# A change to a kernel

A Trainium2 kernel in raw Bass. Each change is traced through the code before it is run; then its result is given, and at the end why.

## The kernel

This version passes the check below. Parts that the changes do not touch are left out, as marked.

~~~python
import numpy as np
from contextlib import ExitStack
import concourse.bass as bass
from concourse import mybir
ALU = mybir.AluOpType
ACT = mybir.ActivationFunctionType
AX = mybir.AxisListType
F32 = mybir.dt.float32
F32R = mybir.dt.float32r
BF16 = mybir.dt.bfloat16
P = 128
BATCH, SEQ, D = 64, 64, 128
TOK = BATCH * SEQ
# ... lines 14 to 16 left out
GB = 4
GTOK = GB * SEQ
GROUPS = TOK // GTOK
LAGS = 8
# ... lines 21 to 29 left out
CHUNKS = (ROUTED[0] + -(-SHARED // P), ROUTED[1])
CW = (3 * P, 2 * P)
# ... lines 32 to 34 left out
FTOK = 512
FGROUPS = TOK // FTOK
C_ID, C_JM, C_HM, C_COS, C_SIN, C_BAND, C_TRI, C_END = 0, 128, 130, 134, 198, 262, 326, 390
# ... lines 38 to 55 left out
def spread_rows():
    row = np.arange(P)
    sel0 = (row % STRIP_E)[:, None] == (np.arange(STRIP_E * I0) // I0)[None, :]
    sel1 = (np.arange(2 * E1) % E1)[:, None] == (np.arange(E1 * P) // P)[None, :]
    return sel0.astype(np.float32), sel1.astype(np.float32)
def build(nc, A, out):
    x_dram = A["x"].rearrange("b s d -> (b s) d").rearrange("(t p) d -> p t d", p=P)
    out_dram = out.rearrange("b s d -> (b s) d").rearrange("(t p) d -> p t d", p=P)
    with ExitStack() as ctx:
        def sb(name, shape, dt=F32):
            return ctx.enter_context(nc.sbuf_tensor(name, shape, dt))
        def sem(name):
            return ctx.enter_context(nc.semaphore(name))
        bank = [ctx.enter_context(nc.psum_tensor(f"bank{i}", [P, 512], F32)) for i in range(8)]
        score = bank[0:4]
        w0, w1, w2, w3 = bank[4:8]
        x = sb("x", [P, TOK])
        xn2T = sb("xn2T", [P, TOK])
        rwT = sb("rwT", [P, TOK], F32R)
        cst = sb("cst", [P, C_END])
# ... lines 76 to 78 left out
        weights = sb("weights", [P, CHUNKS[0] * CW[0]])
        sel = sb("sel", [P, STRIP_E * I0], F32R)
        sel1 = sel[0:2 * E1, 0:E1 * P]
        gates = sb("gates", [P, 4])
# ... lines 83 to 95 left out
        with nc.sbuf_tensor("arena", [P, 6144], F32) as arena:
            pass
        ctxT = arena[:, 0:1024].rearrange("p (u b c s) -> p u b c s", u=2, b=GB, c=2)
# ... lines 99 to 106 left out
        xnT = arena[:, 1024:1536].rearrange("p (u n) -> p u n", u=2)
        rope = arena[:, 1536:2560].rearrange("p (u n) -> p u n", u=4)
        kr = sb("kr", [P, GTOK])
        km = arena[:, 2560:4608].rearrange("p (u b h s) -> p u b h s", u=2, b=GB, h=4)
        qT = arena[:, 4608:5120].rearrange("p (u n) -> p u n", u=2)
# ... lines 112 to 116 left out
        on = arena[:, 5120:5632].rearrange("p (u t e) -> p u t e", u=2, t=2)
        aT = sb("aT", [P, GTOK])
        xb = sb("xb", [P, 2, GTOK])
# ... lines 120 to 130 left out
        gsum = sb("gsum", [P, 16])
        cmp = sb("cmp", [P, 2, P])
        rank = sb("rank", [P, 16])
        masked = sb("masked", [P, 2 * E0])
        top8 = sb("top8", [P, 2, 8])
        rest = sb("rest", [P, 2 * E0])
        wsel = sb("wsel", [P, 2 * E0])
# ... lines 138 to 144 stand in the diff
            names = (
                "weights", "tanh", "prep",
                "stats", "varp", "rstd", "xn", "xt", "xt_copied", "kp", "k_read", "k_roped", "k_masked",
                "qp", "q_read", "q_done", "vp", "v_masked", "v_done",
                "scores", "max_done", "shifted", "probs", "pt", "pt_copied", "op", "rden", "o_done",
                "at", "at_copied", "xb", "y", "resid", "stats2", "varp2", "rstd2", "xn2", "x2t", "x2t_copied",
                "x2_kept", "lg", "lg_read", "route_v", "route_p", "p2v", "v2p", "rt", "rt_copied", "a2v", "v2a", "chain",
                "x_hi", "x_lo", "w_hi", "w_lo", "gate", "up", "spread", "act", "prod", "hid", "h_hi", "h_lo", "down",
                "y_copied", "yt", "x_done")
            S = {name: sem(f"{name}{L}") for name in names}
            S["ctx"] = [sem(f"ctx_loaded{L}_{i}") for i in range(2)]
# ... lines 156 to 158 left out
        layers = [layer_semaphores(0), layer_semaphores(1)]
        block = ctx.enter_context(nc.Block())
        def first(value, n):
            return isinstance(value, int) and value == n
        held = {}
        def hold(eng, semaphore, value):
            eng.wait_ge(semaphore, value)
            if not isinstance(value, int):
                n = held.setdefault((eng.engine, semaphore.name), len(held))
                if eng.engine == mybir.EngineType.Pool:
                    eng.tensor_tensor(idle[:, n:n + 1], mhalf[:, 0:1], mhalf[:, 1:2], ALU.add)
                else:
                    eng.tensor_copy(idle[:, n:n + 1], cst[:, 0:1])
        def slots(eng, step):
            def has_group(j):
                return [0 <= j - lag < GROUPS for lag in range(LAGS)]
            for j in range(LAGS):
                step(j, j % 2, *has_group(j))
            with eng.Fori(0, (GROUPS - LAGS) // 2) as i:
                for h in range(2):
                    step(i * 2 + LAGS + h, h, *has_group(LAGS))
            for j in range(GROUPS, GROUPS + LAGS - 1):
                step(j, j % 2, *has_group(j))
        def pairs(eng, group):
            group(0, 0)
            with eng.Fori(0, (FGROUPS - 2) // 2) as i:
                group(i * 2 + 1, 1)
                group(i * 2 + 2, 0)
            group(FGROUPS - 1, 1)
# ... lines 188 to 198 stand in the diff
                sp.dma_start(wv[:], A[pre + "wv"]).then_inc(S["weights"], 16)
                sp.dma_start(wo[:], A[pre + "wo"]).then_inc(S["weights"], 16)
                r = A[pre + "router"]
                sp.dma_start(wr[:, 0:r.shape[1]], r).then_inc(S["weights"], 16)
                sp.dma_start(brow[:, 0, :], A[pre + "bo"].rearrange("(a n) -> a n", a=1).to_broadcast([P, P])).then_inc(S["weights"], 16)
                if L == 0:
                    sp.dma_start(brow[:, 1, 0:E0], A["L0_ffn_gate_bias"].rearrange("(a n) -> a n", a=1).to_broadcast([P, E0])).then_inc(S["weights"], 16)
                else:
# ... lines 207 to 220 stand in the diff
                sp.dma_start(b2[h * E1:(h + 1) * E1, :], A["L1_ffn_b2"]).then_inc(s_ffw, 16)
# ... lines 222 to 228 stand in the diff
            def attention(L):
                S = layers[L]
                pe.wait_ge(s_setup, 3)
                pe.wait_ge(S["weights"], N_SMALL[L])
                if L:
                    pe.wait_ge(layers[0]["x_done"], FGROUPS)
                def step(j, par, n, f, m, v, b, c, r, k):
                    F, M, V, B, C, K = j - 1, j - 2, j - 3, j - 4, j - 5, j - 7
                    odd = 1 - par
                    def peeled(*js):
                        return isinstance(j, int) and j in js
                    def scores(u, half):
# ... lines 241 to 243 left out
                        if half == 0 and not first(M, 0):
                            pe.wait_ge(S["probs"], M * 4 + (u - 3))
                        rows = slice(32 * u, 32 * u + 32)
                        for bb in range(half * 2, half * 2 + 2):
                            out = score[u][bb % 2 * SEQ:(bb % 2 + 1) * SEQ, half * 256:(half + 1) * 256]
                            mm = pe.matmul(out, qT[rows, par, bb * SEQ:(bb + 1) * SEQ], km[rows, par, bb, :, :],
                                           start=half == 0, stop=False, skip_group_check=True)
                        if L == 0 and half:
                            mm = pe.matmul(score[u][:, :], idb[:], band[:].unsqueeze(1).to_broadcast([P, 8, 64]),
# ... lines 253 to 255 left out
                    def shift(u):
                        pe.wait_ge(S["max_done"], M * 4 + (u + 1))
                        pe.matmul(score[u][:, :], idr[:], nmax[:, u, :].unsqueeze(2).to_broadcast([P, 8, 64]),
# ... lines 259 to 269 left out
                    def values(u):
# ... lines 271 to 274 left out
                        if not (u == 0 and first(V, 0)):
                            pe.wait_ge(S["o_done"], V * 4 + u)
                        for pair in range(4):
                            h = u * 4 + pair % 2 * 2
                            for b2 in range(2):
                                mm = pe.matmul(w[b2 * SEQ:(b2 + 1) * SEQ, pair * 2 * VW:(pair + 1) * 2 * VW],
                                               work2[:, u % 2, pair * P + b2 * SEQ:pair * P + (b2 + 1) * SEQ],
                                               vm[:, odd, pair // 2 * 2 + b2, h:h + 2, :], start=True, stop=True,
                                               skip_group_check=True)
                        mm.then_inc(S["op"], 1)
                    def turn_x():
                        pe.wait_ge(S["xn"], F + 1)
                        if not v and not first(F, 0):
                            pe.wait_ge(S["q_read"], F)
                        for t in range(2):
                            mm = pe.transpose(w0[:, t * P:(t + 1) * P], xn[:, odd, t, :], ident)
                        mm.then_inc(S["xt"], 1)
                    def project(n, w, rhs, done):
                        for h in range(2 - L):
                            mm = pe.matmul(w[:, h * GTOK:(h + 1) * GTOK], wq[:, n, h * P:(h + 1) * P], rhs,
# ... lines 295 to 301 stand in the diff
                        pe.wait_ge(S["k_read"], F + 1)
                        project(0, w0, xnT[:, odd, :], S["qp"])
                    def project_v():
                        if c:
                            pe.wait_ge(S["lg_read"], C + 1)
                        elif b:
                            pe.wait_ge(S["resid"], B + 1)
                        elif not first(F, 0):
                            pe.wait_ge(S["v_masked"], F)
                        for bb in range(GB):
                            mm = pe.matmul(w1[:, bb * P:(bb + 1) * P], ctxT[:, odd, bb, :, :], wv[:], start=True, stop=True)
                        mm.then_inc(S["vp"], 1)
                    def back_attn():
                        pe.wait_ge(S["o_done"], B * 4 + 4)
                        if peeled(GROUPS + 2, GROUPS + 3):
# ... lines 317 to 319 left out
                        for t in range(2):
                            mm = pe.transpose(w1[:, t * P:(t + 1) * P], on[:, par, t, :], ident)
                        mm.then_inc(S["at"], 1)
                    def back_out():
                        pe.wait_ge(S["at_copied"], B + 1)
# ... lines 325 to 327 left out
                    def back_turn():
                        pe.wait_ge(S["xn2"], C + 1)
                        if b:
                            pe.wait_ge(S["resid"], B + 1)
# ... lines 332 to 342 left out
                    def back_weights():
                        E = (E0, E1)[L]
                        pe.wait_ge(S["route_v"], K + 1)
                        if f:
                            pe.wait_ge(S["q_read"], F + 1)
# ... lines 348 to 351 left out
                        mm.then_inc(S["rt"], 1)
# ... lines 353 to 357 left out
                    if v: values(0); turn(1)
# ... lines 359 to 364 left out
                    if v: values(1); turn(2)
# ... lines 366 to 368 left out
                    if v: values(2)
# ... lines 370 to 374 left out
                    if v: values(3)
# ... lines 376 to 379 left out
            def mixture(L):
                S = layers[L]
                chunks, routed, lag = CHUNKS[L], ROUTED[L], DLAG[L]
                pe.wait_ge(s_ffw, (2 * 16, 6 * 16)[L])
                pe.wait_ge(s_sel, 16 * (L + 1))
                pe.wait_ge(S["x2_kept"], GROUPS)
                pe.wait_ge(S["rt_copied"], GROUPS)
                pe.wait_ge(S["x2t_copied"], GROUPS)
                pe.wait_ge(S["o_done"], GROUPS * 4)
# ... lines 389 to 395 left out
                def down(g, c, ring):
                    pe.wait_ge(S["h_lo"], g * chunks + (c + 1))
                    if c == 0:
                        if not first(g, 0):
# ... lines 400 to 406 left out
                def turn_back(g):
                    pe.wait_ge(S["y_copied"], g + 1)
                    if not first(g, 0):
                        pe.wait_ge(S["x_done"], g)
                    for t in range(4):
                        mm = pe.transpose(bank[7][:, t * P:(t + 1) * P], ysb[:, t * P:(t + 1) * P], cst[:, C_ID:C_ID + P])
                    mm.then_inc(S["yt"], 1)
                def group(g, u):
                    k0 = g * chunks
                    x_parts = [xin[:, u, a, :] for a in range(2)]
                    for c in range(chunks):
                        used = not first(g, 0) or c >= 2
# ... lines 419 to 421 left out
                        pe.wait_ge(S["w_lo"], k0 + (c + 1))
                        if used:
                            pe.wait_ge(S["act"], k0 + (c - 1))
                        split_product(bank[c % 2][:, :], parts(slot, 0), x_parts, True, True).then_inc(S["gate"], 1)
                        if L == 0:
                            if used:
                                pe.wait_ge(S["prod"], k0 + (c - 1))
                            split_product(bank[2 + c % 2][:, :], parts(slot, 1), x_parts, True, True).then_inc(S["up"], 1)
                        if c < routed:
                            if used:
                                pe.wait_ge(S["hid"], k0 + (c - 1))
# ... lines 433 to 441 left out
                        elif not first(g, 0):
                            down(g - 1, chunks - lag + c, 1 - u)
                        if c == lag + 1 and not first(g, 0):
                            turn_back(g - 1)
                pairs(pe, group)
                for c in range(chunks - lag, chunks):
                    down(FGROUPS - 1, c, 1)
                turn_back(FGROUPS - 1)
            for L in range(2):
                attention(L)
                mixture(L)
        @block.scalar
        def _(act):
# ... lines 455 to 472 stand in the diff
                    def exps(u):
                        act.wait_ge(S["shifted"], M * 4 + (u + 1))
                        act.activation(work[:, u, :], score[u][:, :], ACT.Exp, scale=scale).then_inc(S["probs"], 1)
                    def keep_weights():
                        act.wait_ge(S["rt"], K + 1)
                        act.activation(rwT[0:2 * E, bass.ds(K * GTOK, GTOK)], w0[0:2 * E, 0:GTOK], ACT.Copy).then_inc(S["rt_copied"], 1)
                    def copy_attn():
                        act.wait_ge(S["at"], B + 1)
                        act.activation(aT[:], w1[:, 0:GTOK], ACT.Copy).then_inc(S["at_copied"], 1)
                    def copy_xn():
                        act.wait_ge(S["xt"], F + 1)
                        act.activation(xnT[:, odd, :], w0[:, 0:GTOK], ACT.Copy).then_inc(S["xt_copied"], 1)
                    def copy_xn2():
# ... lines 486 to 488 left out
                        act.activation(ysb[:, 0:GTOK], w1[:, 0:GTOK], ACT.Copy).then_inc(S["x2t_copied"], 1)
                    def mask_keys():
                        if L == 0:
                            act.wait_ge(S["k_roped"], F + 1)
                        else:
                            act.wait_ge(S["kp"], F + 1)
                            if first(F, 0):
                                act.wait_ge(S["prep"], 1)
                        for h in range(4):
                            if L == 0:
                                a = act.activation(km[:, odd, :, h, :], kr[:].rearrange("p (b s) -> p b s", s=SEQ), ACT.Copy,
                                                   scale=cst[:, C_HM + h:C_HM + h + 1])
                            else:
                                a = act.activation(km[:, odd, :, h, :], w0[:, 0:GTOK].rearrange("p (b s) -> p b s", s=SEQ), ACT.Identity,
                                                   bias=bk4[:, h:h + 1], scale=cst[:, C_HM + h:C_HM + h + 1])
                        a.then_inc(S["k_masked"], 1)
                    def read_logits():
                        if L == 1 and not first(C, 0):
                            act.wait_ge(S["p2v"], C)
                        act.wait_ge(S["lg"], C + 1)
                        if L == 0:
                            act.activation(sg[:], w1[:, 0:2 * E0], ACT.Exp, scale=-1.0).then_inc(S["lg_read"], 1)
                        else:
                            act.activation(sg[:, 0:2 * E1], w1[:, 0:2 * E1], ACT.Copy).then_inc(S["lg_read"], 1)
# ... lines 513 to 519 stand in the diff
                    if m: exps(0)
                    if f: copy_xn()
                    if v: copy_turned(2)
                    if m: exps(1)
                    if f and L == 1: mask_keys()
                    if c: copy_xn2()
                    if v: copy_turned(3)
# ... lines 527 to 536 left out
                last = FGROUPS * chunks
                act.wait_ge(s_ffw, (2 * 16, 6 * 16)[L])
                act.wait_ge(S["x2_kept"], GROUPS)
                act.wait_ge(S["rt_copied"], GROUPS)
                act.wait_ge(S["at"], GROUPS)
                act.wait_ge(S["lg"], GROUPS)
                def split_input(g, u):
                    if not (first(g, 0) or first(g, 1)):
                        act.wait_ge(S["down"], (g - 1) * chunks)
                    act.activation(xin[:, u, 0, :], xn2T[:, bass.ds(g * FTOK, FTOK)], ACT.Copy).then_inc(S["x_hi"], 1)
                    act.activation(xin[0:2 * E, u, 2, :], rwT[0:2 * E, bass.ds(g * FTOK, FTOK)].bitcast(F32), ACT.Copy).then_inc(S["x_hi"], 1)
                def split_weights(n, c, slot):
                    if not (isinstance(n, int) and n < RING[L]):
                        act.wait_ge(S["down"], n - (RING[L] - 1))
                    act.activation(wsplits[L][:, slot % RING[L], 0, 0:CW[L]], weights[:, c * CW[L]:(c + 1) * CW[L]],
                                   ACT.Copy).then_inc(S["w_hi"], 1)
                def split_hidden(n, c):
                    act.wait_ge(S["hid"], n + 1)
                    if not (isinstance(n, int) and n < 2):
                        act.wait_ge(S["down"], n - 1)
                    act.activation(hsplit[:, c % 2, 0, :], work2[:, c % 2, :], ACT.Copy).then_inc(S["h_hi"], 1)
                def copy_sum(g):
                    act.wait_ge(S["down"], (g + 1) * chunks)
                    if not first(g, 0):
                        act.wait_ge(S["yt"], g)
                    act.activation(ysb[:], bank[6][:, :], ACT.Copy).then_inc(S["y_copied"], 1)
                def group(g, u):
                    k0 = g * chunks
                    if first(g, 0):
# ... lines 566 to 568 left out
                    for c in range(chunks):
                        if c + AHEAD[L] < chunks or not first(g, FGROUPS - 1):
                            split_weights(k0 + (c + AHEAD[L]), (c + AHEAD[L]) % chunks, u * chunks + c + AHEAD[L])
                        if c == DLAG[L] and not first(g, 0):
                            copy_sum(g - 1)
                        act.wait_ge(S["gate"], k0 + (c + 1))
                        if not first(g, 0) or c >= 2:
                            act.wait_ge(S["hid" if L else "prod"], k0 + (c - 1))
# ... lines 577 to 581 left out
                        if not first(g, 0) or c >= 1:
                            split_hidden(k0 + (c - 1), c - 1)
                        if c == chunks // 2 and not first(g, FGROUPS - 1):
                            split_input(g + 1, 1 - u)
                pairs(act, group)
                split_hidden(last - 1, chunks - 1)
                copy_sum(FGROUPS - 1)
        @block.vector
        def _(dve):
            dve.wait_ge(s_const, 16)
# ... lines 592 to 604 stand in the diff
                                      brow[:, 1, :].rearrange("p (n t d) -> p n t d", t=2, d=HD),
                                      cst[:, C_JM:C_JM + 2].unsqueeze(1).unsqueeze(3).to_broadcast([P, 8, 2, HD]), ALU.mult)
                dve.tensor_scalar(bk4[:], cst[:, C_HM:C_HM + 4], bcol[:, 1:2] if L else 0.0, None, ALU.mult).then_inc(S["prep"], 1)
                def step(j, par, n, f, m, v, b, c, r, k):
# ... lines 609 to 614 stand in the diff
                        hold(dve, S["stats"], j + 1)
                        for t in range(2):
                            a = dve.bn_aggr(mv[:, par, t, :], st[:, par, t, :])
                        a.then_inc(S["varp"], 1)
                    def norm_apply():
                        dve.wait_ge(S["rstd"], j * 2 + 2)
                        for t in range(2):
                            a = dve.tensor_scalar(xn[:, par, t, :], x[:, bass.ds(j * GTOK + t * P, P)],
                                                  mv[:, par, t, 0:1], rs[:, par, t:t + 1], ALU.subtract, ALU.mult)
                        a.then_inc(S["xn"], 1)
                    def max_rows(u):
                        dve.wait_ge(S["scores"], M * 4 + (u + 1))
                        dve.tensor_reduce(nmax[:, u, :], score[u][:].rearrange("p (a k) -> p a k", k=SEQ), AX.X, ALU.max,
                                          negate=True).then_inc(S["max_done"], 1)
                    def outs(u):
# ... lines 630 to 632 left out
                        dve.reciprocal(rden[:, odd, :, :], o[:, :, :, HD]).then_inc(S["rden"], 1)
                        dve.wait_ge(S["rden"], V * 4 + (u + 1))
                        dve.tensor_tensor(on[:, odd, :, 32 * u:32 * u + 32].rearrange("p t (h d) -> p t h d", d=HD),
                                          o[:, :, :, 0:HD], rden[:, odd, :, :].unsqueeze(3).to_broadcast([P, 2, 4, HD]),
                                          ALU.mult).then_inc(S["o_done"], 1)
                    def rotate(n, w, ready, read):
                        dve.wait_ge(ready, F + 1)
                        if n == 0:
                            if not first(F, 0):
                                dve.wait_ge(S["k_roped"], F)
                        else:
                            if not first(F, 0):
                                dve.wait_ge(S["q_done"], F)
                        for h in range(2):
                            a = dve.tensor_tensor(rope[:, 2 * n + h, :].rearrange("p (b s) -> p b s", s=SEQ),
                                                  w[:, h * GTOK:(h + 1) * GTOK].rearrange("p (b s) -> p b s", s=SEQ),
                                                  cst[:, C_COS + 64 * h:C_COS + 64 * h + 64].unsqueeze(1).to_broadcast([P, GB, 64]),
                                                  ALU.mult)
                        a.then_inc(read, 1)
                    def mask_values():
                        dve.wait_ge(S["vp"], F + 1)
                        dve.tensor_tensor(vm[:, odd, :, :, 0:HD].rearrange("p b (n t) d -> p (b n) t d", t=2),
                                          w1[:].rearrange("p (n t d) -> p n t d", t=2, d=HD),
                                          cst[:, C_JM:C_JM + 2].unsqueeze(1).unsqueeze(3).to_broadcast([P, GB * 8, 2, HD]),
                                          ALU.mult).then_inc(S["v_masked"], 1)
                    def residual():
                        dve.wait_ge(S["y"], B + 1)
                        dve.wait_ge(S["xb"], B + 1)
                        xs = x[:, bass.ds(B * GTOK, GTOK)]
                        dve.scalar_tensor_tensor(xs, w1[:, 0:GTOK], gates[:, L:L + 1], xb[:, par, :], ALU.mult, ALU.add).then_inc(S["resid"], 1)
                        hold(dve, S["resid"], B + 1)
                        for t in range(2):
                            a = dve.bn_stats(st2[:, t, :], x[:, bass.ds(B * GTOK + t * P, P)])
                        a.then_inc(S["stats2"], 1)
                        hold(dve, S["stats2"], B + 1)
                        for t in range(2):
                            a = dve.bn_aggr(mv2[:, par, t, :], st2[:, t, :])
                        a.then_inc(S["varp2"], 1)
                    def norm2_apply():
                        dve.wait_ge(S["rstd2"], C * 2 + 2)
                        for t in range(2):
                            a = dve.tensor_scalar(xn2[:, t, :], x[:, bass.ds(C * GTOK + t * P, P)],
                                                  mv2[:, odd, t, 0:1], rs2[:, odd, t:t + 1], ALU.subtract, ALU.mult)
# ... lines 676 to 682 left out
                    def score_three():
                        dve.wait_ge(S["v2a"], C * 3 + 2)
                        dve.tensor_tensor(choice[:].rearrange("p (t e) -> p t e", e=E0), sc[:].rearrange("p (t e) -> p t e", e=E0),
                                          brow[:, 1, 0:E0].unsqueeze(1).to_broadcast([P, 2, E0]), ALU.add).then_inc(S["v2a"], 1)
                    def score_four():
                        hold(dve, S["v2a"], C * 3 + 3)
# ... lines 689 to 691 left out
                    def score_logits():
# ... lines 693 to 696 left out
                        dve.tensor_tensor(choice[:, 0:2 * E1].rearrange("p (t e) -> p t e", e=E1), lg,
                                          top8[:, 0, 0:2].unsqueeze(2).to_broadcast([P, 2, E1]), ALU.subtract).then_inc(S["v2a"], 1)
# ... lines 699 to 712 left out
                    def pick_three():
                        dve.wait_ge(S["chain"], R * links + 2)
                        dve.scalar_tensor_tensor(ws, rest[:], MASKED * 0.5, sc[:], ALU.is_lt, ALU.mult).then_inc(S["chain"], 1)
                    def pick_best_two():
                        dve.wait_ge(S["a2v"], R + 1)
                        dve.wait_ge(S["p2v"], R + 1)
                        dve.tensor_tensor(ws, sc[:, 0:2 * E], masked[:, 0:2 * E], ALU.mult).then_inc(S["chain"], 1)
# ... lines 720 to 729 left out
                    def weigh_four():
                        hold(dve, S["chain"], R * links + links - 2)
                        dve.scalar_tensor_tensor(wt, wt, (RSCALE, 1.0)[L], wsum[:].unsqueeze(2).to_broadcast([P, 2, E]),
                                                 ALU.mult, ALU.mult).then_inc(S["chain"], 1)
# ... lines 734 to 736 left out
                    def weigh_six():
# ... lines 738 to 740 left out
                        if not first(R, 0):
                            dve.wait_ge(S["rt"], R)
                        dve.tensor_copy(parts[:, :, 0, :], kept.bitcast(F32).rearrange("p (t e) -> p t e", e=strip))
                        dve.tensor_tensor(parts[:, :, 1, :], ws.rearrange("p (t e) -> p t e", e=strip),
                                          kept.bitcast(F32).rearrange("p (t e) -> p t e", e=strip),
                                          ALU.subtract).then_inc(S["route_v"], 1)
                    def bias_queries():
                        dve.wait_ge(S["qp"], F + 1)
                        dve.tensor_scalar(qT[:, odd, :], w0[:, 0:GTOK], bcol[:, 0:1], None, ALU.add).then_inc(S["q_done"], 1)
# ... lines 750 to 782 left out
                dve.wait_ge(S["pt_copied"], GROUPS * 4)
                def split_input(g, u):
                    dve.wait_ge(S["x_hi"], g * 2 + 2)
                    dve.tensor_tensor(xin[:, u, 1, :], xn2T[:, bass.ds(g * FTOK, FTOK)], xin[:, u, 0, :].bitcast(F32),
                                      ALU.subtract).then_inc(S["x_lo"], 1)
                def split_hidden(n, c):
                    dve.wait_ge(S["h_hi"], n + 1)
                    dve.tensor_tensor(hsplit[:, c % 2, 1, :], work2[:, c % 2, :], hsplit[:, c % 2, 0, :].bitcast(F32),
                                      ALU.subtract).then_inc(S["h_lo"], 1)
                def add_sum(g):
                    dve.wait_ge(S["yt"], g + 1)
                    xs = x[:, bass.ds(g * FTOK, FTOK)]
                    dve.scalar_tensor_tensor(xs, bank[7][:, :], gates[:, 2 + L:3 + L], xs, ALU.mult, ALU.add).then_inc(S["x_done"], 1)
                def group(g, u):
                    k0 = g * chunks
                    if first(g, 0):
# ... lines 799 to 812 stand in the diff
                            dve.wait_ge(S["spread"], g * routed + (c + 1))
                            dve.tensor_tensor(held, work[:, (2 + c % 2, c % 2)[L], :], bank[4 + c % 2][:, :],
# ... lines 815 to 821 stand in the diff
                        if c == chunks // 2 and not first(g, FGROUPS - 1):
                            split_input(g + 1, 1 - u)
                pairs(dve, group)
                split_hidden(FGROUPS * chunks - 1, chunks - 1)
                add_sum(FGROUPS - 1)
                dve.wait_ge(S["x_done"], FGROUPS)
        @block.gpsimd
        def _(pool):
            pool.memset(mhalf[:], -0.5).then_inc(s_half, 1)
            pool.dma_start(sel[:], A["sel0"]).then_inc(s_sel, 16)
            pool.wait_ge(s_half, 1)
# ... lines 833 to 840 stand in the diff
                    def add_bias():
                        if not (first(V, 0) or first(V, 1)):
                            pool.wait_ge(S["resid"], V - 1)
                        pool.tensor_tensor(xb[:, odd, :].rearrange("p (t d) -> p t d", d=P),
                                           x[:, bass.ds(V * GTOK, GTOK)].rearrange("p (t d) -> p t d", d=P),
                                           gbo[:].unsqueeze(1).to_broadcast([P, 2, P]), ALU.add).then_inc(S["xb"], 1)
                    def deviation(varp, rstd, group, var, plus, inverse):
                        hold(pool, varp, group + 1)
# ... lines 849 to 851 left out
                    def rope_keys():
                        pool.wait_ge(S["k_read"], F + 1)
                        if not first(F, 0):
                            pool.wait_ge(S["k_masked"], F)
                        pool.tensor_tensor(kr[:], rope[:, 0, :], rope[:, 1, :], ALU.add).then_inc(S["k_roped"], 1)
                    def rope_queries():
                        pool.wait_ge(S["q_read"], F + 1)
                        pool.tensor_tensor(qT[:, odd, :], rope[:, 2, :], rope[:, 3, :], ALU.add).then_inc(S["q_done"], 1)
                    def bias_values():
                        pool.wait_ge(S["v_masked"], F + 1)
                        vals = vm[:, odd, :, :, 0:HD]
                        pool.tensor_tensor(vals, vals, bvm[:].rearrange("p (h d) -> p h d", d=HD).unsqueeze(1).to_broadcast([P, GB, HEADS, HD]),
                                           ALU.add).then_inc(S["v_done"], 1)
                    if r and L == 0:
                        pool.wait_ge(S["v2p"], R + 1)
                        route0(R)
                    if r and L == 1:
                        pool.wait_ge(S["lg_read"], R + 1)
                        route1(R)
                    if b: deviation(S["varp2"], S["rstd2"], B, mv2[:, par, :, 1], ve2[:, par, :], rs2[:, par, :])
# ... lines 872 to 888 stand in the diff
                    c = cmp[:, 1, 0:64].rearrange("p (i j) -> p i j", j=4)
                    link(pool.tensor_tensor(cmp[:, 0, 0:32].rearrange("p (i j) -> p i j", j=2), c[:, :, 0:2], c[:, :, 2:4], ALU.add))
                    c = cmp[:, 0, 0:32].rearrange("p (i j) -> p i j", j=2)
                    link(pool.tensor_tensor(rank[:], c[:, :, 0], c[:, :, 1], ALU.add))
                def route0(B):
                    n = [0]
# ... lines 895 to 901 stand in the diff
                    if not first(B, 0):
# ... lines 903 to 920 stand in the diff
                    for c in range(chunks):
                        slot = (u * chunks + c) % RING[L]
                        pool.wait_ge(S["w_hi"], g * chunks + (c + 1))
                        pool.tensor_tensor(wsplits[L][:, slot, 1, 0:CW[L]], weights[:, c * CW[L]:(c + 1) * CW[L]],
                                           wsplits[L][:, slot, 0, 0:CW[L]].bitcast(F32), ALU.subtract).then_inc(S["w_lo"], 1)
                pairs(pool, group)
def kernel(**inputs):
    import concourse.bacc as _bacc
    from concourse.bass_utils import run_bass_kernel_spmd as _run
    I = {k: np.asarray(v) for k, v in inputs.items()}
# ... lines 931 to 937 stand in the diff
        w = I["L0_xattn_w" + s].T
        a["L0_w" + s] = np.concatenate([w, w[:, swap]], axis=1)
        a["L1_w" + s] = I["L1_xattn_W_" + s]
    a["L0_wv"], a["L1_wv"] = I["L0_xattn_wv"].T, I["L1_xattn_W_v"]
    a["L0_wo"], a["L1_wo"] = I["L0_xattn_wo_w"].T, I["L1_xattn_W_o"]
    a["L0_bo"], a["L1_bo"] = I["L0_xattn_wo_b"], I["L1_xattn_b_o"]
    a["L1_bq"], a["L1_bk"], a["L1_bv"] = I["L1_xattn_b_q"], I["L1_xattn_b_k"], I["L1_xattn_b_v"]
    a["L0_router"], a["L1_router"] = I["L0_ffn_gate_w"].T, I["L1_ffn_Wg"]
    rows = CHUNKS[0] * P
    gate, up, down = np.zeros((3, rows, D), np.float32)
    gate[:ROUTED0], up[:ROUTED0] = I["L0_ffn_Wg"].reshape(ROUTED0, D), I["L0_ffn_Wu"].reshape(ROUTED0, D)
    gate[ROUTED0:ROUTED0 + SHARED], up[ROUTED0:ROUTED0 + SHARED] = I["L0_ffn_Sg"], I["L0_ffn_Su"]
    down[:ROUTED0] = I["L0_ffn_Wd"].transpose(0, 2, 1).reshape(ROUTED0, D)
    down[ROUTED0:ROUTED0 + SHARED] = I["L0_ffn_Sd"].T
    turned = [w.reshape(CHUNKS[0], P, D).transpose(2, 0, 1) for w in (gate, up)]
    a["mix0"] = np.concatenate(turned + [down.reshape(CHUNKS[0], P, D).transpose(1, 0, 2)], axis=2).reshape(P, -1)
    w1 = I["L1_ffn_W1"].transpose(1, 0, 2).reshape(D, CHUNKS[1], P)
    w2 = I["L1_ffn_W2"].reshape(CHUNKS[1], P, D).transpose(1, 0, 2)
    a["mix1"] = np.concatenate([w1, w2], axis=2).reshape(P, -1)
    a["b1"] = I["L1_ffn_b1"].reshape(CHUNKS[1], P).T
    nc = _bacc.Bacc("TRN2", target_bir_lowering=False, num_devices=1)
    arrays, args = {}, {}
    for name, v in a.items():
        v = np.ascontiguousarray(v)
        arrays[f"in_{name}"] = v
        args[name] = nc.dram_tensor(f"in_{name}", v.shape, mybir.dt.from_np(v.dtype), kind="ExternalInput").ap()
    out = nc.dram_tensor("out_0", (BATCH, SEQ, D), F32, kind="ExternalOutput").ap()
# ... lines 965 to 967 left out
~~~

## The check

Each version is built for the chip and then run in the instruction-level simulator with its race detector on. The run must end, and the outputs must be finite and agree with the reference within bounds. A version can fail by a data race, a semaphore race, a deadlock, NaN or inf, wrong values, a read of memory that it has not written, or a refusal by the build. The simulator fills memory that was never written with NaN and refuses most reads of bytes that still belong to an earlier tile.

## Change 1, to the kernel above

~~~diff
--- before.py
+++ after.py
@@ -138,7 +138,7 @@
         wsum = sb("wsum", [P, 2])
         rw = sb("rw", [P, 4 * E0])
         rwr = sb("rwr", [P, 2 * E0], F32R)
-        s_const = sem("s_const"); s_x = sem("s_x"); s_ffw = sem("s_ffw"); s_sel = sem("s_sel")
+        s_const = sem("s_const"); s_x = [sem(f"s_x{i}") for i in range(4)]; s_ffw = sem("s_ffw"); s_sel = sem("s_sel")
         s_setup = sem("s_setup"); s_half = sem("s_half"); s_ones = sem("s_ones")
         s_out = sem("s_out")
         def layer_semaphores(L):
@@ -188,11 +188,11 @@
         @block.sync
         def _(sp):
             sp.dma_start(cst[:], A["cst"]).then_inc(s_const, 16)
-            S = layers[0]
             def small(L, S):
                 pre = f"L{L}_"
-                sp.dma_start(gates[:, 0:2], A["g_xattn"].rearrange("(a n) -> a n", a=1).to_broadcast([P, 2])).then_inc(S["weights"], 16)
-                sp.dma_start(gates[:, 2:4], A["g_ffn"].rearrange("(a n) -> a n", a=1).to_broadcast([P, 2])).then_inc(S["weights"], 16)
+                if L == 0:
+                    sp.dma_start(gates[:, 0:2], A["g_xattn"].rearrange("(a n) -> a n", a=1).to_broadcast([P, 2])).then_inc(S["weights"], 16)
+                    sp.dma_start(gates[:, 2:4], A["g_ffn"].rearrange("(a n) -> a n", a=1).to_broadcast([P, 2])).then_inc(S["weights"], 16)
                 for n, s in enumerate(("q", "k")):
                     src = A[pre + "w" + s]
                     sp.dma_start(wq[:, n, 0:src.shape[1]], src).then_inc(S["weights"], 16)
@@ -207,14 +207,21 @@
                     sp.dma_start(brow[:, 1, :], A["L1_bv"].rearrange("(a n) -> a n", a=1).to_broadcast([P, P])).then_inc(S["weights"], 16)
                     sp.dma_start(bcol[:, 0:1], A["L1_bq"].rearrange("(n a) -> n a", a=1)).then_inc(S["weights"], 16)
                     sp.dma_start(bcol[:, 1:2], A["L1_bk"].rearrange("(n a) -> n a", a=1)).then_inc(S["weights"], 16)
+            def load_x(first_part, last_part):
+                tiles = TOK // P // 4
+                for t in range(first_part * tiles, last_part * tiles, tiles):
+                    sp.dma_start(x[:, t * P:(t + tiles) * P].rearrange("p (t d) -> p t d", d=P),
+                                 x_dram[:, t:t + tiles, :]).then_inc(s_x[t // tiles], 16)
+            load_x(0, 1)
             small(0, layers[0])
-            for t in range(0, 32, 8):
-                sp.dma_start(x[:, t * P:(t + 8) * P].rearrange("p (t d) -> p t d", d=P), x_dram[:, t:t + 8, :]).then_inc(s_x, 16)
+            load_x(1, 4)
             for part in range(2):
                 cols = slice(part * CHUNKS[0] // 2 * CW[0], (part + 1) * CHUNKS[0] // 2 * CW[0])
                 sp.dma_start(weights[:, cols], A["mix0"][:, cols]).then_inc(s_ffw, 16)
+            sp.wait_ge(layers[0]["rt"], GROUPS)
+            sp.wait_ge(layers[0]["route_v"], GROUPS)
+            small(1, layers[1])
             sp.wait_ge(layers[0]["x_done"], FGROUPS)
-            small(1, layers[1])
             sp.dma_start(weights[:, 0:CHUNKS[1] * CW[1]], A["mix1"]).then_inc(s_ffw, 16)
             sp.dma_start(b1[:], A["b1"]).then_inc(s_ffw, 16)
             for h in range(2):
@@ -222,7 +229,7 @@
             sp.wait_ge(layers[1]["x_done"], FGROUPS)
             sp.dma_start(out_dram, x[:].rearrange("p (t d) -> p t d", d=P)).then_inc(s_out, 16)
             sp.wait_ge(s_out, 16)
-        N_SMALL = [9 * 16, 11 * 16]
+        N_SMALL = [9 * 16, 9 * 16]
         @block.tensor
         def _(pe):
             ident = cst[:, C_ID:C_ID + P]
@@ -295,7 +302,7 @@
                                            start=True, stop=True)
                         mm.then_inc(done, 1)
                     def project_k():
-                        pe.wait_ge(S["ctx"][odd], (F - odd) * 16 + 32)
+                        pe.wait_ge(S["ctx"][odd], (F - odd) * 8 + 16)
                         pe.wait_ge(S["xt_copied"], F + 1)
                         project(1, w0, ctxT[:, odd, :, 0, :], S["kp"])
                     def project_q():
@@ -455,18 +462,19 @@
             for L in range(2):
                 S = layers[L]
                 E = (E0, E1)[L]
-                act.wait_ge(S["weights"], N_SMALL[L])
-                act.activation(gates[:], gates[:], ACT.Tanh).then_inc(S["tanh"], 1)
+                def load_context(j, par):
+                    act.dma_start(arena[:, par * 2 * GTOK:(par + 1) * 2 * GTOK],
+                                  A["ctxT"][:, bass.ds(j * 2 * GTOK, 2 * GTOK)]).then_inc(S["ctx"][par], 16)
+                if L:
+                    act.wait_ge(layers[0]["x_done"], FGROUPS)
+                load_context(0, 0)
+                if L == 0:
+                    act.wait_ge(S["weights"], N_SMALL[L])
+                    act.activation(gates[:], gates[:], ACT.Tanh).then_inc(S["tanh"], 1)
                 scale = (HD ** 0.5, HD ** -0.5)[L]
                 def step(j, par, n, f, m, v, b, c, r, k):
                     F, M, V, B, C, K = j - 1, j - 2, j - 3, j - 4, j - 5, j - 7
                     odd = 1 - par
-                    def load_context():
-                        if not (first(j, 0) or first(j, 1)):
-                            act.wait_ge(S["vp"], j - 1)
-                        src = A["ctxT"][:, bass.ds(j * GTOK, GTOK)].rearrange("d (b s) -> d b s", s=SEQ)
-                        for u in range(2):
-                            act.dma_start(ctxT[:, par, :, u, :], src).then_inc(S["ctx"][par], 16)
                     def copy_turned(u):
                         act.wait_ge(S["pt"], V * 4 + (u + 1))
                         act.activation(work2[:, u % 2, :], (w0, w3, w3, w3)[u][:, :], ACT.Copy).then_inc(S["pt_copied"], 1)
@@ -513,7 +521,10 @@
                     def keep_xn2():
                         act.wait_ge(S["x2t_copied"], C + 1)
                         act.activation(xn2T[:, bass.ds(C * GTOK, GTOK)], ysb[:, 0:GTOK], ACT.Copy).then_inc(S["x2_kept"], 1)
-                    if n: load_context()
+                    if n and not first(j, 0):
+                        if not first(j, 1):
+                            act.wait_ge(S["vp"], j - 1)
+                        load_context(j, par)
                     if v: copy_turned(0)
                     if b: copy_attn()
                     if v: copy_turned(1)
@@ -592,13 +603,15 @@
             dve.tensor_copy(idr[:], cst[:, C_ID:C_ID + P]).then_inc(s_setup, 1)
             dve.tensor_copy(idb[:], cst[:, C_ID:C_ID + P]).then_inc(s_setup, 1)
             dve.tensor_copy(band[:], cst[:, C_BAND:C_BAND + 64]).then_inc(s_setup, 1)
-            dve.wait_ge(s_x, 64)
             dve.tensor_copy(vm[:].rearrange("p a b h x -> p (a b h) x")[:, :, HD].rearrange("p (n t) -> p n t", t=2),
                             cst[:, C_JM:C_JM + 2].unsqueeze(1).to_broadcast([P, GB * HEADS, 2])).then_inc(s_ones, 1)
             for L in range(2):
                 S = layers[L]
                 E = (E0, E1)[L]
-                dve.wait_ge(S["tanh"], 1)
+                if L == 0:
+                    dve.wait_ge(S["tanh"], 1)
+                else:
+                    dve.wait_ge(S["weights"], N_SMALL[L])
                 dve.tensor_scalar(gbo[:], brow[:, 0, :], gates[:, L:L + 1], None, ALU.mult)
                 if L:
                     dve.tensor_tensor(bvm[:].rearrange("p (n t d) -> p n t d", t=2, d=HD),
@@ -609,6 +622,11 @@
                     F, M, V, B, C, R = j - 1, j - 2, j - 3, j - 4, j - 5, j - 6
                     odd = 1 - par
                     def norm_stats():
+                        if L == 0 and (first(j, 0) or first(j, 4)):
+                            dve.wait_ge(s_x[j // 4], 16)
+                        if L == 0 and first(j, LAGS - 1):
+                            dve.wait_ge(s_x[2], 16)
+                            dve.wait_ge(s_x[3], 16)
                         for t in range(2):
                             a = dve.bn_stats(st[:, par, t, :], x[:, bass.ds(j * GTOK + t * P, P)])
                         a.then_inc(S["stats"], 1)
@@ -799,14 +817,15 @@
                         split_input(g, u)
                     for c in range(chunks):
                         held = work2[:, c % 2, :]
+                        used_before = not first(g, 0) or c >= 1
                         if L == 0:
                             dve.wait_ge(S["act"], k0 + (c + 1))
                             dve.wait_ge(S["up"], k0 + (c + 1))
                             dve.tensor_tensor(work[:, 2 + c % 2, :], work[:, c % 2, :], bank[2 + c % 2][:, :],
                                               ALU.mult).then_inc(S["prod"], 1)
-                            dve.wait_ge(S["prod"], k0 + (c + 1))
-                        else:
-                            dve.wait_ge(S["act"], k0 + (c + 1))
+                        if L == 0 and used_before:
+                            split_hidden(k0 + (c - 1), c - 1)
+                        dve.wait_ge(S["act" if L else "prod"], k0 + (c + 1))
                         if not first(g, 0) or c >= 2:
                             dve.wait_ge(S["h_lo"], k0 + (c - 1))
                         if c < routed:
@@ -815,7 +834,7 @@
                                               ALU.mult).then_inc(S["hid"], 1)
                         else:
                             dve.tensor_copy(held, work[:, 2 + c % 2, :]).then_inc(S["hid"], 1)
-                        if not first(g, 0) or c >= 1:
+                        if L and used_before:
                             split_hidden(k0 + (c - 1), c - 1)
                         if c == 5 and not first(g, 0):
                             add_sum(g - 1)
@@ -833,8 +852,6 @@
             for L in range(2):
                 S = layers[L]
                 pool.wait_ge(S["prep"], 1)
-                if L:
-                    pool.dma_start(sel1, A["sel1"]).then_inc(s_sel, 16)
                 def step(j, par, n, f, m, v, b, c, r, k):
                     F, V, B, R = j - 1, j - 3, j - 4, j - 6
                     odd = 1 - par
@@ -872,17 +889,19 @@
                     if f and L == 0: rope_keys(); rope_queries()
                     if n: deviation(S["varp"], S["rstd"], j, mv[:, par, :, 1], ve[:, par, :], rs[:, par, :])
                     if v: add_bias()
+                    if L and first(j, LAGS - 1):
+                        pool.dma_start(sel1, A["sel1"]).then_inc(s_sel, 16)
                     if f and L == 1: bias_values()
                 def ranks(link, val):
-                    for t in range(2):
-                        vj = val[:, t * 8:t * 8 + 8].unsqueeze(1).to_broadcast([P, 8, 8])
-                        vi = val[:, t * 8:t * 8 + 8].unsqueeze(2).to_broadcast([P, 8, 8])
-                        gt = cmp[:, 0, t * 64:t * 64 + 64].rearrange("p (i j) -> p i j", j=8)
-                        eq = cmp[:, 1, t * 64:t * 64 + 64].rearrange("p (i j) -> p i j", j=8)
-                        link(pool.tensor_tensor(gt, vj, vi, ALU.subtract))
-                        link(pool.tensor_scalar(eq, gt, 0.0, None, ALU.is_equal))
-                        link(pool.tensor_scalar(gt, gt, 0.0, None, ALU.is_gt))
-                        link(pool.tensor_tensor(eq, eq, cst[:, C_TRI:C_END].rearrange("p (i j) -> p i j", j=8), ALU.mult))
+                    values = val[:, 0:16].rearrange("p (t e) -> p t e", t=2)
+                    vj = values.unsqueeze(2).to_broadcast([P, 2, 8, 8])
+                    vi = values.unsqueeze(3).to_broadcast([P, 2, 8, 8])
+                    gt, eq = cmp[:, 0, :], cmp[:, 1, :]
+                    link(pool.tensor_tensor(gt.rearrange("p (t i j) -> p t i j", i=8, j=8), vj, vi, ALU.subtract))
+                    link(pool.tensor_scalar(eq, gt, 0.0, None, ALU.is_equal))
+                    link(pool.tensor_scalar(gt, gt, 0.0, None, ALU.is_gt))
+                    eq2 = eq.rearrange("p (t n) -> p t n", t=2)
+                    link(pool.tensor_tensor(eq2, eq2, cst[:, C_TRI:C_END].unsqueeze(1).to_broadcast([P, 2, 64]), ALU.mult))
                     link(pool.tensor_tensor(cmp[:, 0, :], cmp[:, 0, :], cmp[:, 1, :], ALU.add))
                     c = cmp[:, 0, :].rearrange("p (i j) -> p i j", j=8)
                     link(pool.tensor_tensor(cmp[:, 1, 0:64].rearrange("p (i j) -> p i j", j=4), c[:, :, 0:4], c[:, :, 4:8], ALU.add))
@@ -895,7 +914,7 @@
                     def link(ins):
                         n[0] += 1
                         ins.then_inc(S["route_p"], 1)
-                        hold(pool, S["route_p"], B * 14 + n[0])
+                        hold(pool, S["route_p"], B * 10 + n[0])
                     link(pool.tensor_tensor(gsum[:], gtop[:, :, 0], gtop[:, :, 1], ALU.add))
                     ranks(link, gsum)
                     link(pool.tensor_scalar(rank[:], rank[:], float(TOPG0), None, ALU.is_lt))
@@ -903,18 +922,18 @@
                         pool.wait_ge(S["route_v"], B)
                     pool.tensor_tensor(masked[:].rearrange("p (g e) -> p g e", e=8), choice[:].rearrange("p (g e) -> p g e", e=8),
                                        rank[:].unsqueeze(2).to_broadcast([P, 16, 8]), ALU.mult).then_inc(S["p2v"], 1)
-                    assert n[0] == 14, n[0]
+                    assert n[0] == 10, n[0]
                 def route1(B):
                     n = [0]
                     def link(ins):
                         n[0] += 1
                         ins.then_inc(S["route_p"], 1)
-                        hold(pool, S["route_p"], B * 12 + n[0])
+                        hold(pool, S["route_p"], B * 8 + n[0])
                     ranks(link, sg)
                     if not first(B, 0):
                         hold(pool, S["route_v"], B)
                     pool.tensor_scalar(masked[:, 0:16], rank[:], 2.0, None, ALU.is_lt).then_inc(S["p2v"], 1)
-                    assert n[0] == 12, n[0]
+                    assert n[0] == 8, n[0]
                 slots(pool, step)
                 chunks = CHUNKS[L]
                 def group(g, u):
@@ -931,7 +950,7 @@
     swap = np.concatenate([np.arange(64, 128), np.arange(0, 64)])
     a = {"cst": constants(), "x": I["x"]}
     a["sel0"], a["sel1"] = spread_rows()
-    a["ctxT"] = I["ctx_1024"].reshape(TOK, D).T
+    a["ctxT"] = np.repeat(I["ctx_1024"].transpose(2, 0, 1)[:, :, None], 2, axis=2).reshape(D, 2 * TOK)
     for n in ("g_xattn", "g_ffn", "L0_ffn_gate_bias", "L1_ffn_b2"):
         a[n] = I[n]
     for s in "qk":
~~~

### Trace

1. Hunks, in order.
 - `s_x` becomes four semaphores.
 - Sync: `gates` is loaded for L0 only. `load_x` splits the x load into parts. `small(1)` moves ahead of the `x_done` wait, behind `rt` and `route_v`.
 - `N_SMALL[1]` goes from 11*16 to 9*16.
 - PE: the `ctx` wait becomes `(F - odd) * 8 + 16`.
 - ACT: one context DMA per group into `arena`, with group 0 hoisted. Tanh is L0 only, and L1 waits for `x_done`.
 - DVE: the wait for `s_x` 64 goes, L1 waits on `weights`, and `norm_stats` gains `s_x` waits.
 - DVE mixture: in L0 `split_hidden` moves ahead of the `hid` write.
 - Pool: the `sel1` DMA moves to j = 7. `ranks` handles both tiles at once, so the link counts become 10 and 8.
 - Host: `ctxT` is duplicated to [128, 8192].

2. x parts. `tiles` = 4096/128/4 = 8, so t = 0, 8, 16, 24 gives `s_x[0..3]`, 1024 columns or four groups each. Does any group get read before its part lands? DVE waits `s_x[0]` at j=0, `s_x[1]` at j=4 (`j // 4`), and parts 2 and 3 at j = LAGS-1 = 7. Group 8 is first read at j=8, the first Fori trip. Those three j are Python ints, so `first` is true there. Pool's `add_bias` reads x of group V = j-3 after `deviation` held on `varp` of group j (or, once n ends, after earlier ones), so DVE's wait precedes it. `residual` writes group j-4, already landed. The ones copy, which lost its wait, reads only `cst`, covered by `s_const`.

3. Weight counts. L0: two gates, q, k, wv, wo, router, bo, gate bias = 9. L1: q, k, wv, wo, router, bo, bv, bq, bk = 9. Both match `N_SMALL`, so neither wait hangs or passes early.

4. `small(1)` overwrites wq, wv, wo, wr, brow and bcol while the L0 mixture may be running. Who could still read the L0 copies? `wq`, `wv`, `wo` and `wr` feed PE. Slots run j = 0..22, and at j=22 only K = 15 is live, so the sixteenth `rt` follows every projection. The Trainium skill's TensorE page says matmuls start and complete in program order, so `rt` at 16 covers them. `brow[:, 1, 0:E0]` is read by DVE in `score_three` for C = j-5. The sixteenth `route_v` is for R = 15 at j=21, later on DVE's in-order queue than C = 15 at j=20. `brow[:, 0]` was read at setup. `bcol` is read in L1 only: `bcol[:, 1:2] if L else 0.0`. Whether these tensors share bytes with a mixture buffer lies in left-out allocations. Printed accesses show none.

5. Gates. Tanh runs once over all four columns in L0, and DVE waited `tanh` of L0. L1 reads `gates[:, 1:2]` and `[:, 3:4]`, never rewritten. A second tanh would have needed a reload, and both are gone together. A hidden wait on `tanh` of L1 cannot be checked; the printed one is replaced by `weights`. DVE ends L0 on `x_done`, then waits `weights`, before rewriting `gbo`. Pool's last L0 read of `gbo` came before `xb` 16, which `residual` awaited.

6. Context. `transpose(2, 0, 1)[:, :, None]` of (64, 64, 128) is (128, 64, 1, 64); repeating axis 2 gives (d, b, c, s) flat. Group j takes columns 512j to 512j+511, four batches of 2x64. The destination `arena[:, par*512 : par*512+512]` is exactly `ctxT[:, par]` in order b, c, s. The 3-D shape of the input is not printed, but BATCH by SEQ by D fits the old reshape.
 Semaphore: one DMA of 16 per load on each parity. F=0: 16. F=1, odd=1: 16. F=2: 32. F=7: 64 = four loads (1, 3, 5, 7). F=15: 128 = eight loads. All right.

7. Can a context DMA overwrite a slot still in use? Load j ≥ 2 waits `vp` ≥ j-1, which is the value projection of group j-2, same parity. That also keeps one DMA in flight per semaphore, as the skill's DMA page asks. Loads 0 and 1 have fresh slots in L0. In L1 the arena held mixture operands, and ACT now waits `x_done` FGROUPS. The last `x_done` follows `yt`, which follows every PE product, hence every `w_lo`, `h_lo` and `x_lo` consumed. The group-0 call is not repeated, by `if n and not first(j, 0)`.

8. `sel1`. Pool reaches L1 only after `prep` of L1, which DVE raises after L0's `x_done`, so PE's reads of `sel` are over. j=7 is peeled, so the DMA is issued once. `mixture(1)` waits `s_sel` 32, and the wait at 16 precedes the second increment through the same chain.

9. `ranks`. `vj[t,i,j]` = val[t,j] and `vi` = val[t,i], as before per tile. Three free dimensions on a Pool tensor_tensor: `bias_values` already issues [P, GB, HEADS, HD] with a broadcast, the same rank. `eq2` is 2x64 against the 64-wide triangle, `cmp[:, 0, :]` is 128 wide. Links: 4 + 4 = 8 in `ranks`; route0 adds the sum and the compare for 10. The asserts and the `hold` multipliers agree. Each link still holds before the next, so Pool reads nothing unlanded.

10. DVE mixture, L0. At chunk c, DVE does prod(c), then waits `h_hi` ≥ k0+c, then h_lo(c-1), then hid(c). Does `h_hi` need hid(c)? ACT's `split_hidden(k0+c-1)` waits `hid` ≥ k0+c, raised in DVE's previous chunk, and `act`(c) precedes it on ACT, so that edge closes. It also waits `down` ≥ k0+c-2, i.e. down of chunk c-3, issued in PE chunk c-3+lag. That PE chunk's spread needs `hid` ≥ k0+c+lag-4, available while lag ≤ 4; the old order allowed 5. `DLAG` is not printed. `add_sum` at c == 5 with `turn_back` at lag+1 suggests a small lag, but that is only a hint.

11. Data there: the `work2` slot (c-1)%2 is read before chunk c+1 overwrites it, and `h_lo` ≥ k0+c-1 still guards slot c%2. At g=0, c=1, n=0: `h_hi` 1 needs `hid` 1, done at c=0. At c=0 of a later group, n = k0-1 was finished in the previous group. The last hidden is split after `pairs`. L1 keeps its old order, and its wait is still `act`.

12. Three semaphores are added to roughly 146 printed, under the 256 on the core, of which some are reserved. No SBUF is added.

13. Weighing: no certain fault appears. The remaining doubts are the unprinted `DLAG` and allocations. The riskiest new access is `small(1)` overwriting weights during the mixture, closed by `sp.wait_ge(layers[0]["rt"], GROUPS)` together with the `route_v` wait. The forecast is that the version passes, with a hang at the reordered `split_hidden` as the next likeliest outcome.

Verdict before the run: it passes the check (chance of passing: 87 in 100).

### Result

The version passed the check.

## Why change 1 passed

A near version failed with a semaphore race:

~~~text
SemaphoreRace: DVE (I-11323) waits for semaphore $101 s_x >= 32, which can be met by SP (I-63) (incremented it to 32) and also by SP (I-65) (incremented it to 64): on hardware the wait may pass after either.
~~~

From that version to this one:

~~~diff
--- before.py
+++ after.py
@@ -139,5 +139,5 @@
         rw = sb("rw", [P, 4 * E0])
         rwr = sb("rwr", [P, 2 * E0], F32R)
-        s_const = sem("s_const"); s_x = sem("s_x"); s_ffw = sem("s_ffw"); s_sel = sem("s_sel")
+        s_const = sem("s_const"); s_x = [sem(f"s_x{i}") for i in range(4)]; s_ffw = sem("s_ffw"); s_sel = sem("s_sel")
         s_setup = sem("s_setup"); s_half = sem("s_half"); s_ones = sem("s_ones")
         s_out = sem("s_out")
@@ -212,5 +212,5 @@
                 for t in range(first_part * tiles, last_part * tiles, tiles):
                     sp.dma_start(x[:, t * P:(t + tiles) * P].rearrange("p (t d) -> p t d", d=P),
-                                 x_dram[:, t:t + tiles, :]).then_inc(s_x, 16)
+                                 x_dram[:, t:t + tiles, :]).then_inc(s_x[t // tiles], 16)
             load_x(0, 1)
             small(0, layers[0])
@@ -624,7 +624,8 @@
                     def norm_stats():
                         if L == 0 and (first(j, 0) or first(j, 4)):
-                            dve.wait_ge(s_x, (j // 4 + 1) * 16)
+                            dve.wait_ge(s_x[j // 4], 16)
                         if L == 0 and first(j, LAGS - 1):
-                            dve.wait_ge(s_x, 64)
+                            dve.wait_ge(s_x[2], 16)
+                            dve.wait_ge(s_x[3], 16)
                         for t in range(2):
                             a = dve.bn_stats(st[:, par, t, :], x[:, bass.ds(j * GTOK + t * P, P)])
~~~

The first use of `x` now waits per part, while later x loads are still in flight. `load_x` issues four DMAs of eight tiles, 1024 columns or four groups of 256 tokens each, and `norm_stats` needs only part 0 at j = 0 and part 1 at j = 4. The line that keeps this right is `.then_inc(s_x[t // tiles], 16)`: each semaphore gets one increment of 16 from one DMA, so `dve.wait_ge(s_x[j // 4], 16)` can be met only by the part it means.

The near version differs only there. With one `s_x`, the wait `(j // 4 + 1) * 16` is 32 at j = 4. The message says SP I-63 could meet it, and also SP I-65; completions need not arrive in issue order. The count of 32 therefore did not say which parts had landed. The DMA page of the Trainium skill gives the rule: completion is not FIFO per issuing engine, and each in-flight slot wants its own semaphore. The earlier kernel also shared one `s_x`, but it waited for the full total, `dve.wait_ge(s_x, 64)`, which needs all four.

Parts 2 and 3 are awaited at j = 7, before group 8 is read at j = 8.

On a chip. No chip run of this version is shown, and a pass in the simulator leaves that open.

The trace in hindsight. The forecast was right. Step 2 decided it: it matched parts to groups and each wait to its `s_x` entry. It did not say why one shared counter would fail, though step 7's remark, one DMA in flight per semaphore, is the same rule.

Step 10 rested on the unprinted `DLAG` and on left-out ACT lines, and step 4 on left-out allocations; the run shows neither a hang nor a race there, in the simulator only. Step 5's doubt about a hidden wait on L1's `tanh` is settled likewise. The semaphore count in step 12 recounts to 146.

To carry over. When one wait for the total of several DMAs is split into earlier partial waits, check that every increment a partial wait does not count is ordered after that wait or after the increments it counts, or give each DMA its own semaphore, since otherwise an intermediate count does not say which transfer has landed.
